# A change to a kernel

A Trainium2 kernel in raw Bass. Each change is traced through the code before it is run; then its result is given, and at the end why.

## The inputs

From the reference program:

~~~python
kernel_name = 'mk_perceiver_d1_seqx_r4_6d8b02'
~~~

The reference program's inputs, by name, type and shape:

~~~text
x: float32 [4, 256, 256]
ctx_768: float32 [4, 4096, 192]
L0_xattn_Wq: float32 [256, 256]
L0_xattn_bq: float32 [256]
L0_xattn_Wk: float32 [192, 256]
L0_xattn_bk: float32 [256]
L0_xattn_Wv: float32 [192, 256]
L0_xattn_bv: float32 [256]
L0_xattn_Wo: float32 [256, 256]
L0_xattn_bo: float32 [256]
L0_attn_Wk: float32 [256, 256]
L0_attn_Wq: float32 [256, 256]
L0_attn_Wv: float32 [256, 256]
L0_attn_Wo: float32 [256, 256]
L0_attn_bo: float32 [256]
L0_attn_kln_g: float32 [16]
L0_attn_kln_b: float32 [16]
L0_attn_qln_g: float32 [16]
L0_attn_qln_b: float32 [16]
L0_ffn_slot_init: float32 [64, 256]
L0_ffn_w1: float32 [512, 128]
L0_ffn_b1: float32 [128]
L0_ffn_w2: float32 [128, 64]
L0_ffn_b2: float32 [64]
L0_ffn_tau: float32 [1]
L0_ffn_Wih: float32 [768, 256]
L0_ffn_Whh: float32 [768, 256]
L0_ffn_bih: float32 [768]
L0_ffn_bhh: float32 [768]
L0_ffn_wq: float32 [256, 64]
L0_ffn_bq: float32 [64]
L0_ffn_wk: float32 [256, 64]
L0_ffn_bk: float32 [64]
L0_ffn_wv: float32 [256, 256]
L0_ffn_bv: float32 [256]
L0_ffn_ln_g: float32 [256]
L0_ffn_ln_b: float32 [256]
L0_ffn_wvp: float32 [256, 256]
L0_ffn_bvp: float32 [256]
L0_ffn_wo: float32 [256, 256]
L0_ffn_bo: float32 [256]
~~~

## The kernel

This version passes the check below. Parts that the changes do not touch are left out, as marked.

~~~python
from contextlib import ExitStack
import concourse.bass as bass
from concourse import mybir
ALU = mybir.AluOpType
ACT = mybir.ActivationFunctionType
F32 = mybir.dt.float32
BF16 = mybir.dt.bfloat16
I32 = mybir.dt.int32
AX = mybir.AxisListType
P = 128
B, T, D = 4, 256, 256
S, C = 4096, 192
H = 16
DH = D // H
NT = B * T // P
QT = T // P
NH = B * H
C2 = C - P
CH = 256
NCH = B * S // CH
KLEAD, VLEAD = 20, 17
ST = 16
LEAD = 4
CLIP = 10000.0
EPS = 1e-5
SL = 64
# ... lines 27 to 29 left out
def build(nc, a, out):
    with ExitStack() as ctx:
# ... lines 32 to 37 left out
        def sem(name):
            return ctx.enter_context(nc.semaphore(name))
        st = [psum(f"st{n}") for n in range(3)]
        mxb = [psum(f"mx{n}") for n in range(2)]
        acc = psum("acc")
        misc = psum("misc")
        kps = psum("kps")
# ... lines 45 to 49 left out
        o_sb = sb("o_sb", [P, B, QT, D])
# ... lines 51 to 53 left out
        prob = sb("prob", [P, 8, 512])
        vh = sb("vh", [P, 2, 32, 32])
        ctx4 = sb("ctx4", [P, 4, 2, CH])
        wk = sb("wk", [P, 2, D])
        wv = sb("wv", [P, 2, D])
        wq = sb("wq", [P, 2, D])
# ... lines 60 to 65 stand in the diff
        rowmax = sb("rowmax", [P, QT])
        shift = sb("shift", [P, QT])
        sres = sb("sres", [P, QT])
# ... lines 69 to 72 left out
        stats = sb("stats", [P, NT, 6])
        mv = sb("mv", [P, NT, 2])
        rstd = sb("rstd", [P, NT, 2])
# ... lines 76 to 80 left out
        epsc = sb("epsc", [P, 1])
# ... lines 82 to 93 left out
        bias = {}
# ... lines 95 to 100 left out
        late = v_sb[:, 0:32, :].rearrange("p t d -> p (t d)")
# ... lines 102 to 156 left out
        svo = fq[0:SL, 1024:2048].rearrange("p (b d) -> p b d", b=B)
        alphaT = qoT.rearrange("p g t -> p (g t)")[0:SL, 0:1024].rearrange("p (t q) -> p t q", t=NT)
# ... lines 159 to 165 left out
        q_sb = qw[:, 0:2048].rearrange("p (g t) -> p g t", g=2)
        qres = qw[:, 2048:4096].rearrange("p (g t) -> p g t", g=2)
        q1 = qw[:, 4096:5120].bitcast(BF16).rearrange("p (g t) -> p g t", g=2)
        q2 = qw[:, 5120:6144].bitcast(BF16).rearrange("p (g t) -> p g t", g=2)
        q3 = qw[:, 6144:7168].bitcast(BF16).rearrange("p (g t) -> p g t", g=2)
        kscr = nc.dram_tensor("kscr", [D, 3, B * S], BF16, kind="Internal").ap()
# ... lines 172 to 174 left out
        x_in, w_in, wq_in, bo_in, x_bias = (sem(n) for n in ("x_in", "w_in", "wq_in", "bo_in", "x_bias"))
        consts, rest_set = sem("consts"), sem("rest_set")
        ln_st, ln_ag, ln_sq, ln_rc, ln_xn = (sem(f"ln_{n}") for n in ("stats", "aggr", "sqrt", "recip", "out"))
        xnT_ps, xnT_act, xnT_dve = sem("xnT_ps"), sem("xnT_act"), sem("xnT_dve")
        q_ps, q_full, q_1, q_r1, q_2, q_3 = (sem(f"q_{n}") for n in ("ps", "full", "1", "r1", "2", "3"))
        qscr_w = sem("qscr_written")
        rows_set, ones_set = sem("rows_set"), sem("ones_set")
# ... lines 182 to 187 stand in the diff
        max_ps, max_red = sem("max_ps"), sem("max_red")
        m_row, m_clip, m_1, m_res, m_2, m_3 = (sem(f"m_{n}") for n in ("row", "clip", "1", "res", "2", "3"))
        shift_ps, shift_set, flag_abs, flag_set = (sem(n) for n in ("shift_ps", "shift_set", "flag_abs", "flag_set"))
        low_ps, low_set = sem("low_ps"), sem("low_set")
        st_ps, exp_done, clip_step, clip_done = (sem(n) for n in ("st_ps", "exp_done", "clip_step", "clip_done"))
        pv_done, acc_out, fin_ps, fin_rcp, head_out = (
            sem(n) for n in ("pv_done", "acc_out", "fin_ps", "fin_rcp", "head_out"))
        stored = sem("stored")
        rows_in, late_in, small_in = sem("rows_in"), sem("late_in"), sem("small_in")
        gb_ps, gb_out = sem("gb_ps"), sem("gb_out")
        out_ps, x_new = sem("out_ps"), sem("x_new")
        kq_ps, kq_sum, kq_c, kq_sq, kq_var, kq_sd, kq_rs, kq_n = (
            sem(f"kq_{n}") for n in ("ps", "sum", "centred", "square", "var", "sd", "rs", "normed"))
        v2_ps, v2_out = sem("v2_ps"), sem("v2_out")
        kqT_ps, kT_out, qT_out = sem("kqT_ps"), sem("kT_out"), sem("qT_out")
        v2_zero, a_ps, a_max, a_part, sel_set, shT_ps, shT_out, a_exp, p_used, o2_rc, o2_out = (
            sem(f"a_{n}") for n in ("zero", "ps", "max", "part", "sel", "shT_ps", "shT_out", "exp", "p_used",
                                    "o_recip", "o_out"))
        sm_out, cv_ps, cv_out, tau_out = (sem(n) for n in ("sm_out", "cv_ps", "cv_out", "tau_out"))
        h_ps, h_out, lg_ps, lg_out, l_top, l_rep, l_mask, l_sub, l_exp, l_sum, l_out = (
            sem(f"l_{n}") for n in ("h_ps", "h", "ps", "logits", "top", "replaced", "mask", "sub", "exp",
                                    "sum", "alpha"))
        si_ps, si_den, si_rc, si_out, siT_ps, siT_out = (
            sem(f"si_{n}") for n in ("ps", "den", "recip", "out", "T_ps", "T_out"))
        g_ps, g_rz, g_rh, g_sum, g_n, g_zd, g_new = (
            sem(f"g_{n}") for n in ("ps", "rz", "rh", "sum", "cand", "zdiff", "new"))
        snT_ps, snT_out, qk_ps, qk_out, v4_ps, v4_out = (
# ... lines 215 to 223 stand in the diff
        def wait(eng, s, value):
            if not (isinstance(value, int) and value <= 0):
                eng.wait_ge(s, value)
        def wait_alone(eng, s, value):
            wait(eng, s, value)
            if not isinstance(value, int):
                eng.sem_inc(passed[eng], 1)
        @block.sync
        def _(sp):
            def load_ctx(slot, c):
                src = a["ctxT"][bass.ds(c, 1), :, :].rearrange("o c t -> (o c) t")
                sp.dma_start(ctx4[:, slot, 0, :], src[0:P, :]).then_inc(ctx_in[slot], 16)
                sp.dma_start(ctx4[0:C2, slot, 1, :], src[P:C, :]).then_inc(ctx_in[slot], 16)
            for w, name, row in ((wk, "L0_xattn_Wk", "L0_xattn_bk"), (wv, "L0_xattn_Wv", "L0_xattn_bv")):
                sp.dma_start(w[:, 0, :], a[name][0:P, :]).then_inc(w_in, 16)
# ... lines 239 to 250 stand in the diff
                sp.dma_start(bo[:, n, :], a[name].rearrange("(o n) -> o n", o=1).to_broadcast([P, D])).then_inc(bo_in, 16)
            sp.wait_ge(ones_set, 1)
            for n in range(1, 4):
                sp.dma_start(kst[96:99, n, :], kst[96:99, 0, :]).then_inc(ones_set, 16)
            def write_k(par, c):
                wait_alone(sp, k_3, c + 1)
                for g in range(2):
                    sp.dma_start(kscr[g * P:(g + 1) * P, :, bass.ds(c * CH, CH)],
                                 kparts[:, par, g, :, :]).then_inc(kscr_w[par], 16)
            def load_stacks(b, h, slot):
                done = stacks_in[slot]
                rows, cols = bass.ds(h * DH, DH), bass.ds(b * S, S)
                sp.dma_start(kst[0:48, slot, :], kscr[rows, :, cols].rearrange("d r t -> (d r) t")).then_inc(done, 16)
                for n, r in enumerate((0, 1, 0)):
                    sp.dma_start(kst[48 + 16 * n:64 + 16 * n, slot, :],
                                 kscr[rows, r:r + 1, cols].rearrange("d r t -> (d r) t")).then_inc(done, 16)
                cols = bass.ds(b * T, T)
# ... lines 268 to 317 stand in the diff
                    if k_load:
                        load_ctx(u % 2, i + KLEAD + 2)
                    write_k(u % 2, i + KLEAD)
                if v_load:
                    wait_alone(sp, v_ps, i + VLEAD + 1)
# ... lines 323 to 328 stand in the diff
                sp.dma_start(slots[n * SL:(n + 1) * SL, :], a["L0_ffn_slot_init"]).then_inc(small_in, 16)
                sp.dma_start(slotT[:, :, n * SL:(n + 1) * SL],
                             a["ffn_slotT"].rearrange("(c p) s -> p c s", p=P)).then_inc(small_in, 16)
# ... lines 332 to 337 left out
            with sp.Fori(1, 10, 1) as it:
# ... lines 339 to 349 left out
            with sp.Fori(13, 15, 1) as it:
# ... lines 351 to 358 left out
        def _(pool):
# ... lines 360 to 392 left out
            def k_second(c, par):
                wait_alone(pool, k_r, c + 1)
                pool.tensor_copy(kparts[:, par, :, 1, :], kres[:, par, :, :]).then_inc(k_2, 1)
            def k_third(c, par):
                wait_alone(pool, k_2, c + 1)
                pool.tensor_tensor(kparts[:, par, :, 2, :], kres[:, par, :, :], kparts[:, par, :, 1, :],
                                   ALU.subtract).then_inc(k_3, 1)
            def add_bias(k):
                pool.wait_ge(ln_xn, NT * (k + 1))
                for n in range(4):
                    xs = x_sb[:, 2 * n:2 * n + 2, :]
                    pool.tensor_tensor(xs, xs, bo[:, k, :].unsqueeze(1).to_broadcast([P, 2, D]),
                                       ALU.add).then_inc(x_bias, 1)
# ... lines 406 to 414 stand in the diff
            pool.wait_ge(rest_set, 16)
            copy_vh(0, 0, 0, 0)
            def head(it, u, k_job, v_job, ahead):
# ... lines 418 to 420 left out
                with pool.If(clipping != 0):
                    with pool.Fori(0, ST // 8, 1) as half:
                        for s in range(8):
                            n = i * ST + half * 8 + s
                            p = prob[:, s, :].rearrange("p (n q) -> p n q", n=2)
# ... lines 426 to 430 left out
                            pool.tensor_tensor(p, p, bound, ALU.subtract).then_inc(clip_step, 1)
# ... lines 432 to 435 left out
                with pool.Else():
                    pool.sem_inc(clip_step, 3 * ST)
                    pool.sem_inc(clip_done, ST)
                if ahead:
                    wait_alone(pool, v_out, i + VLEAD if v_job else NCH)
# ... lines 441 to 463 left out
            for j in range(4):
                for part in range(3):
                    pool.wait_ge(sel_set, 1 + 3 * j + part)
                    pool.affine_select(out=sel, in_=sel, compare_op=ALU.not_equal, fill=1.0, base=-(32 * j + part),
# ... lines 468 to 470 left out
        def _(act):
            def norm_sd(k):
                act.wait_ge(ln_ag, NT * (k + 1))
                act.activation(rstd[:, :, 0], mv[:, :, 1], ACT.Sqrt, bias=epsc[:, :]).then_inc(ln_sq, 1)
            def turned(k):
                for n in range(2):
                    act.wait_ge(xnT_ps, 4 * k + n + 1)
                    act.activation(xnT[:, 0, n * 512:(n + 1) * 512], st[n][:, :], ACT.Copy).then_inc(xnT_act, 1)
            def k_first(c, par, before):
                wait(act, k_ps, c + 1)
                wait(act, kscr_w[par], 32 * before)
                act.activation(kparts[:, par, :, 0, :], kps[:, :].rearrange("p (g t) -> p g t", g=2),
                               ACT.Copy).then_inc(k_1, 1)
            def v_copy(bank, c):
# ... lines 485 to 511 stand in the diff
                    wait(act, st_ps, i * ST + s + 1)
                    if s % 2 == 0:
                        wait(act, pv_done, i * 8 + s // 2 - 3)
                    act.activation(prob[:, s % 8, :], st[bank_of[s]][:, :], ACT.Exp).then_inc(exp_done, 1)
                    if s == 1:
                        wait(act, low_ps, i + 1)
# ... lines 518 to 524 stand in the diff
            for u in range(4):
                head(0, u, True, u > 0)
            with act.Fori(1, 11, 1) as it:
# ... lines 528 to 531 left out
            with act.Fori(12, 16, 1) as it:
# ... lines 533 to 535 left out
            turned(1)
            norm_sd(1)
            turned(2)
# ... lines 539 to 559 left out
            for m in range(4):
                act.wait_ge(kqT_ps, 2 * m + 2)
                for e in range(2):
                    act.activation((qeT, qoT)[e][:, :, m * T:(m + 1) * T],
                                   (st[2], mxb[0])[m % 2][:, :].rearrange("p (g t) -> p g t", g=2), ACT.Identity,
                                   bias=gbp[:, 1 + e, 1:2], scale=gbp[:, 1 + e, 0:1]).then_inc(qT_out, 1)
# ... lines 566 to 581 left out
            turned(3)
            act.wait_ge(cv_out, 1)
            for n in range(2):
                act.wait_ge(h_ps, n + 1)
                act.activation(hT[:, n * 512:(n + 1) * 512], (mxb[1], acc)[n][:, :], ACT.Gelu,
                               bias=cvec[:, :]).then_inc(h_out, 1)
            act.wait_ge(l_sub, 1)
            act.activation(lexp, lsub, ACT.Exp).then_inc(l_exp, 1)
            for r in range(2):
                act.wait_ge(g_ps, r + 1)
                act.activation(rz[:, r, :], (mxb[0], misc)[r][:, :], ACT.Sigmoid).then_inc(g_rz, 1)
# ... lines 593 to 595 left out
            for n in range(2):
                act.wait_ge(alT_ps, n + 1)
                act.activation(alphaT[:, 4 * n:4 * n + 4, :].rearrange("p t q -> p (t q)"),
                               (acc, st[0])[n][0:SL, :], ACT.Copy).then_inc(alT_out, 1)
            for n in range(2):
                act.wait_ge(v4_ps, n + 1)
                act.activation(v4[:, 2 * n:2 * n + 2, :].rearrange("p b d -> p (b d)"),
# ... lines 603 to 610 stand in the diff
                               (mxb[1], acc)[n][0:SL, :], ACT.Copy).then_inc(svo_out, 1)
        @block.vector
        def _(dve):
            dve.memset(ctx4[C2:C2 + 1, :, 1, :], 1.0).then_inc(rows_set, 1)
# ... lines 615 to 618 left out
            def k_rest(c, par):
                wait(dve, k_1, c + 1)
                wait(dve, k_3, c - 1)
                dve.tensor_tensor(kres[:, par, :, :], kps[:, :].rearrange("p (g t) -> p g t", g=2),
                                  kparts[:, par, :, 0, :], ALU.subtract).then_inc(k_r, 1)
            def norm(k):
                for j in range(NT):
                    if k > 0 and j % 2 == 0:
                        dve.wait_ge(x_new, 4 * (k - 1) + j // 2 + 1)
                    dve.bn_stats(stats[:, j, :], x_sb[:, j, :]).then_inc(ln_st, 1)
                for j in range(NT):
                    dve.wait_ge(ln_st, NT * k + j + 1)
                    dve.bn_aggr(mv[:, j, :], stats[:, j, :]).then_inc(ln_ag, 1)
                dve.wait_ge(ln_sq, k + 1)
                dve.reciprocal(rstd[:, :, 1], rstd[:, :, 0]).then_inc(ln_rc, 1)
                dve.wait_ge(ln_rc, k + 1)
                for j in range(NT):
                    dve.tensor_scalar(xn[:, j, :], x_sb[:, j, :], mv[:, j, 0:1], rstd[:, j, 1:2],
                                      ALU.subtract, ALU.mult).then_inc(ln_xn, 1)
            def turned(k):
# ... lines 639 to 671 stand in the diff
                wait(dve, max_ps, j * ST + s + 1)
                dve.reduce_max(mxp[:, par, s // 8, s % 8:s % 8 + 1], mxb[s % 2][:, :], AX.X).then_inc(max_red, 1)
            def shift_step(j, slot, n):
                if n == 0:
                    wait(dve, max_red, (j + 1) * ST)
                    dve.reduce_max(rowmax[:, :], mxp[:, slot % 2, :, :], AX.X).then_inc(m_row, 1)
                elif n == 1:
                    wait(dve, m_row, j + 1)
                    dve.tensor_scalar(shift[:, :], rowmax[:, :], CLIP, -CLIP, ALU.min, ALU.max).then_inc(m_clip, 1)
                elif n == 2:
                    wait(dve, m_clip, j + 1)
                    wait(dve, shift_ps, j)
                    dve.tensor_scalar(sparts[:, :, 0], shift[:, :], -1.0, None, ALU.mult).then_inc(m_1, 1)
                elif n == 3:
                    wait(dve, m_1, j + 1)
                    dve.scalar_tensor_tensor(sres[:, :], shift[:, :], -1.0, sparts[:, :, 0],
                                             ALU.mult, ALU.subtract).then_inc(m_res, 1)
                elif n == 4:
                    wait(dve, m_res, j + 1)
                    dve.tensor_copy(sparts[:, :, 1], sres[:, :]).then_inc(m_2, 1)
                elif n == 5:
                    wait(dve, m_2, j + 1)
                    dve.tensor_tensor(sparts[:, :, 2], sres[:, :], sparts[:, :, 1], ALU.subtract).then_inc(m_3, 1)
                elif n == 6:
                    wait(dve, shift_ps, j + 1)
                    dve.tensor_copy(qst[96:99, slot, :], misc[96:99, 0:T]).then_inc(shift_set, 1)
                elif n == 7:
# ... lines 699 to 701 left out
            SHIFT_AT = {LEAD + n: n for n in range(6)} | {12: 6, 13: 7}
            def max_step(it, u, s, near, far):
                i = it * 4 + u
                if s < LEAD and near:
                    reduce_step(i + 1, (u + 1) % 2, s + ST - LEAD)
                elif s >= LEAD and far:
                    reduce_step(i + 2, u % 2, s - LEAD)
                if SHIFT_AT.get(s) is not None and near:
# ... lines 710 to 720 stand in the diff
            def normalise(i):
                wait(dve, fin_rcp, i + 1)
                dve.tensor_tensor(o_sb[:, bass.ds(i // H, 1), :, bass.ds(i % H * DH, DH)]
                                  .rearrange("p o q d -> p (o q) d"), done[:, :, 0:DH],
                                  rcp[:, :].unsqueeze(2).to_broadcast([P, QT, DH]), ALU.mult).then_inc(head_out, 1)
            done = misc[:, 0:64].rearrange("p (q d) -> p q d", q=2)
            def save_acc(i):
                wait(dve, pv_done, 8 * (i + 1))
                wait(dve, fin_ps, i)
                dve.tensor_copy(accs[:, :], acc[:, 0:T]).then_inc(acc_out, 1)
            def head(it, u, k_job, near, far):
# ... lines 732 to 734 left out
                wait(dve, clip_done, ST * i)
                dve.tensor_scalar(flag[96:97, :], flagf[96:97, :], NEAR, None, ALU.is_gt).then_inc(flag_set, 1)
                for s in range(ST):
# ... lines 738 to 740 left out
                    if s == 9 and k_job:
                        k_rest(i + KLEAD, u % 2)
                    if s == 7 and not first:
                        take_sums(i - 1)
                    if s == 8 and not first:
                        normalise(i - 1)
            for u in range(4):
                head(0, u, True, True, True)
            with dve.Fori(1, 11, 1) as it:
                for u in range(4):
                    head(it, u, True, True, True)
            with dve.Fori(11, 15, 1) as it:
                for u in range(4):
                    head(it, u, False, True, True)
# ... lines 755 to 766 left out
            four = (mxb[1], acc, misc, kps)
            turned(1)
# ... lines 769 to 771 left out
            dve.tensor_scalar(gbp[:, :, :].rearrange("p n k -> p (n k)"), misc[:, 0:6], D ** -0.25, None,
                              ALU.mult).then_inc(gb_out, 1)
            turned(2)
            ring = (st[0], st[1], st[2], mxb[0])
# ... lines 776 to 808 left out
            def a_maxima(n):
                b, r = n // 4, n % 4
                bank = (setB, setA)[n % 2]
# ... lines 812 to 815 left out
            def a_shift(b):
                tok = slice(2 * b, 2 * b + 2)
                part = [aparts[:, tok, :].rearrange("p t (j c) -> p (t j) c", j=4)[:, :, n:n + 10:3] for n in range(3)]
# ... lines 819 to 830 left out
            def a_norm(u):
                bank, inv = setA[:, u % 2, :], arcp[u % 2]
# ... lines 833 to 896 left out
            for r in range(2):
                dve.wait_ge(g_n, r + 1)
                dve.tensor_tensor(y[:, r, :], slots[:, :], cand[:, r, :], ALU.subtract).then_inc(g_zd, 1)
                dve.wait_ge(g_zd, 2 * r + 1)
                dve.tensor_tensor(y[:, r, :], y[:, r, :], rz[:, r, D:2 * D], ALU.mult).then_inc(g_zd, 1)
# ... lines 902 to 904 left out
            dve.tensor_copy(snT.rearrange("p c s -> p (c s)"), st[1][:, :]).then_inc(snT_out, 1)
            dve.wait_ge(qk_ps, 1)
            dve.tensor_scalar(qkT[:, 0, :], st[2][0:SL, 0:T], QS ** -0.5, None, ALU.mult).then_inc(qk_out, 1)
            dve.tensor_copy(qkT[:, 1, :], st[2][0:SL, T:2 * T]).then_inc(qk_out, 1)
            dve.wait_ge(c_ps, 1)
            sc = mxb[0][:, 0:2 * SL].rearrange("p (r s) -> p r s", r=2)
            dve.reduce_max(smx[:, :, 0], sc, AX.X).then_inc(c_max, 1)
            dve.wait_ge(c_max, 1)
            dve.tensor_tensor(att, sc, smx[:, :, 0:1].to_broadcast([P, 2, SL]), ALU.subtract).then_inc(c_sub, 1)
# ... lines 914 to 916 left out
            dve.reciprocal(smx[:, :, 2], smx[:, :, 1]).then_inc(c_sum, 1)
            dve.wait_ge(c_sum, 2)
            dve.tensor_tensor(att, att, smx[:, :, 2:3].to_broadcast([P, 2, SL]), ALU.mult).then_inc(c_out, 1)
            dve.wait_ge(cT_ps, 1)
            dve.tensor_copy(attT.rearrange("p r s -> p (r s)"), misc[0:SL, 0:2 * P]).then_inc(cT_out, 1)
            dve.wait_ge(cm_ps, 1)
            dve.wait_ge(g_new, 2)
# ... lines 924 to 938 stand in the diff
                                  ALU.mult, ALU.add).then_inc(yT_out, 1)
            dve.wait_ge(sv_ps, 1)
            for m in range(2):
                dve.tensor_scalar(svT[:, m, :], st[1][:, m * T:(m + 1) * T], colv[:, 2, m:m + 1], None,
                                  ALU.add).then_inc(sv_out, 1)
            add_out(2, (st[2], mxb[0], misc, kps))
        @block.tensor
        def _(pe):
            def turn(k, src, ready, per):
                for n in range(4):
                    c, half = n // 2, n % 2
                    bank = (st[0], st[1], st[2], mxb[0])[n]
                    for j in range(4):
                        t = half * 4 + j
                        if c == 0:
                            pe.wait_ge(ready, per(t))
                        tr = pe.matmul(bank[:, j * P:(j + 1) * P], src(t, c), ident[:, :], start=True, stop=True)
# ... lines 956 to 965 stand in the diff
            def project_v(bank, slot, t):
                for n in range(2):
                    rows = P if n == 0 else C2 + 1
                    mm = pe.matmul(bank[:, t * D:(t + 1) * D], ctx4[0:rows, slot, n, t * P:(t + 1) * P],
                                   wv[0:rows, n, :], start=(n == 0), stop=(n == 1))
                if t == 1:
                    mm.then_inc(v_ps, 1)
            def max_step(j, slot, s):
                qt, n = s // 8, s % 8
                wait(pe, max_red, j * ST + s - 1)
                pe.matmul(mxb[s % 2][:, :], qst[0:96, slot, qt * P:(qt + 1) * P],
                          kst[0:96, slot, n * 512:(n + 1) * 512], start=True, stop=True).then_inc(max_ps, 1)
            def max_ahead(it, u, s, near, far):
                i = it * 4 + u
                if s < LEAD and near:
                    max_step(i + 1, (u + 1) % 4, s + ST - LEAD)
                elif s >= LEAD and far:
                    if s == LEAD:
                        wait(pe, stacks_in[(u + 2) % 4], 128 * (it + (u + 2) // 4 + 1))
                    max_step(i + 2, (u + 2) % 4, s - LEAD)
                if s == 11 and near:
                    wait(pe, m_3, i + 2)
                    wait(pe, head_out, i)
                    wait(pe, low_set, i + 1)
                    for qt in range(QT):
# ... lines 991 to 1010 stand in the diff
            for n in range(4):
                g, half = n // 2, n % 2
                for c in range(2):
# ... lines 1014 to 1041 stand in the diff
                for r in range(4):
                    n = 4 * g + r
                    mm = pe.matmul(acc[32 * r:32 * r + 32, 0:T], vh[:, par, n, :],
                                   prob[:, (n // 2) % 8, (n % 2) * T:(n % 2 + 1) * T],
# ... lines 1046 to 1053 left out
            def head(it, u, k_job, v_job, near, far):
                i = it * 4 + u
                first = isinstance(it, int) and i == 0
                for s in range(ST):
                    if s == 0:
                        wait(pe, shift_set, i + 1)
                        wait(pe, exp_done, i * ST - 3)
                    elif s == 1:
                        wait(pe, exp_done, i * ST)
                    elif s >= 3:
                        wait(pe, exp_done, i * ST + (s - 2 if s < 15 else 14))
                    for n in range(2):
                        mm = pe.matmul(st[bank_of[s]][:, n * T:(n + 1) * T],
# ... lines 1067 to 1073 left out
                                  start=True, stop=True).then_inc(low_ps, 1)
                    if s == 1 and not first:
                        for g in (6, 7):
# ... lines 1077 to 1089 stand in the diff
                    if s in (5, 9, 13):
                        if s == 5:
                            wait(pe, vh_ready, i + 1)
# ... lines 1093 to 1101 left out
            with pe.Fori(1, 11, 1) as it:
# ... lines 1103 to 1106 left out
            with pe.Fori(12, 15, 1) as it:
# ... lines 1108 to 1153 left out
            for m in range(4):
                for which in range(2):
                    bank = ring[which * 2 + m % 2]
# ... lines 1157 to 1165 left out
            def a_scores(n):
                b, r = n // 4, n % 4
                g, e = r // 2, r % 2
                bank = (setB, setA)[n % 2]
# ... lines 1170 to 1297 left out
            for b in range(B):
                rows = slice((b % 2) * SL, (b % 2 + 1) * SL)
# ... lines 1300 to 1339 left out
            pe.wait_ge(alT_out, 2)
            for b in range(B):
                to = (mxb[1], acc)[b // 2][0:SL, (b % 2) * D:(b % 2 + 1) * D]
                for c in range(2):
                    pe.matmul(to, snT[:, c, b * SL:(b + 1) * SL], wt["L0_ffn_wv"][:, c, :], start=(c == 0), stop=False)
                mm = pe.matmul(to, ones[0:1, 0:SL], bias["L0_ffn_bv"], start=False, stop=True)
# ... lines 1346 to 1348 left out
            for b in range(B):
                mm = pe.matmul(mxb[0][(b % 2) * SL:(b % 2 + 1) * SL, (b // 2) * SL:(b // 2 + 1) * SL],
# ... lines 1351 to 1358 left out
            for b in range(B):
                mm = pe.matmul(kps[(b % 2) * SL:(b % 2 + 1) * SL, (b // 2) * D:(b // 2 + 1) * D],
                               attT[:, b // 2, (b % 2) * SL:(b % 2 + 1) * SL], v4[:, b, :], start=True, stop=True)
            mm.then_inc(cm_ps, 1)
            last = (st[2], mxb[0], misc, kps)
            for n in range(4):
# ... lines 1365 to 1371 stand in the diff
                                      ident[:, :])
            tr.then_inc(yT_ps, 1)
            pe.wait_ge(yT_out, 2)
            for m in range(2):
                for c in range(2):
                    mm = pe.matmul(st[1][:, m * T:(m + 1) * T], wt["L0_ffn_wvp"][:, c, m * P:(m + 1) * P],
                                   yT[:, c, :], start=(c == 0), stop=(c == 1))
            mm.then_inc(sv_ps, 1)
            pe.wait_ge(sv_out, 2)
            for b in range(B):
                to = (mxb[1], acc)[b // 2][0:SL, (b % 2) * D:(b % 2 + 1) * D]
# ... lines 1383 to 1385 left out
                if b % 2:
                    mm.then_inc(svo_ps, 1)
            for n in range(4):
                pe.wait_ge(svo_out, n // 2 + 1)
                for j in range(2):
                    t = 2 * n + j
                    to = last[n][:, j * D:(j + 1) * D]
                    if j == 1:
                        pe.matmul(to, ones[0:1, 0:P], bias["L0_ffn_bo"], start=True, stop=False)
                    mm = pe.matmul(to, alphaT[:, t, :], svo[:, n, :], start=False, stop=True)
# ... lines 1396 to 1417 left out
~~~

## The check

Each version is built for the chip and then run in the instruction-level simulator with its race detector on. The run must end, and the outputs must be finite and agree with the reference within bounds. A version can fail by a data race, a semaphore race, a deadlock, NaN or inf, wrong values, a read of memory that it has not written, or a refusal by the build. The simulator fills memory that was never written with NaN and refuses most reads of bytes that still belong to an earlier tile. The race detector takes semaphore waits and drains, with what follows from them, as order. Queue order serves between TensorE's matmuls and transposes, except in the row-tile case below; on another engine it does not order a compute instruction's write after an earlier compute instruction's read, whatever the distance. It also counts as data races, when nothing orders them, two engines on one PSUM bank and 32-partition quadrant, reads included; two matmuls from different row tiles of one tiling mode into one bank and quadrant; and two Pool instructions in which different Q7 cores both read or both write the same 16 partitions, the cores being counted from each operand's start partition. A wait on an engine's compute instruction covers its earlier compute instructions. Most reads of SBUF or PSUM bytes last written under another tensor's name are refused, padding included.

## Change 1, to the kernel above

~~~diff
--- before.py
+++ after.py
@@ -60,6 +60,12 @@
         bq = sb("bq", [P, 2])
         kparts = sb("kparts", [P, 2, 2, 3, CH], BF16)
         kres = sb("kres", [P, 2, 2, CH])
+        kspare = (prob[:, 5:8, :].rearrange("p n q -> p (n q)").bitcast(BF16)
+                  .rearrange("p (n g r t) -> p n g r t", n=2, g=2, r=3))
+        def early_parts(c):
+            return (kparts, kspare)[c % 4 // 2][:, c % 2, :, :, :]
+        def early_bank(c):
+            return (kps, acc)[c % 2]
         low = sb("low", [P, T])
         accs = sb("accs", [P, T])
         mxp = sb("mxp", [P, 2, QT, 8])
@@ -182,6 +188,7 @@
         ctx_in = [sem(f"ctx_in{n}") for n in range(4)]
         k_ps, k_1, k_r, k_2, k_3 = (sem(f"k_{n}") for n in ("ps", "1", "res", "2", "3"))
         kscr_w = [sem(f"k_written{n}") for n in range(2)]
+        spare_w = [sem(f"k_spare_written{n}") for n in range(2)]
         v_ps, v_out = sem("v_ps"), sem("v_out")
         stacks_in = [sem(f"stacks_in{n}") for n in range(4)]
         vh_ready = sem("vh_ready")
@@ -215,9 +222,8 @@
             sem(n) for n in ("snT_ps", "snT_out", "qk_ps", "qk_out", "v4_ps", "v4_out"))
         c_ps, c_max, c_sub, c_exp, c_sum, c_out, cT_ps, cT_out, cm_ps, y_out = (
             sem(f"c_{n}") for n in ("ps", "max", "sub", "exp", "sum", "att", "attT_ps", "attT", "comm", "y"))
-        y_st, y_ag, y_sd, y_rs, y_n, yT_ps, yT_out, sv_ps, sv_out, svo_ps, svo_out, alT_ps, alT_out = (
-            sem(f"y_{n}") for n in ("stats", "aggr", "sd", "recip", "normed", "T_ps", "T_out", "sv_ps", "sv",
-                                    "svo_ps", "svo", "alphaT_ps", "alphaT"))
+        yT_ps, yT_out, sv_ps, sv_out, svo_ps, svo_out, alT_ps, alT_out = (
+            sem(f"y_{n}") for n in ("T_ps", "T_out", "sv_ps", "sv", "svo_ps", "svo", "alphaT_ps", "alphaT"))
         bank_of = [s % 3 for s in range(15)] + [1]
         passed = {nc.sync: sem("sp_passed"), nc.gpsimd: sem("pool_passed")}
         block = ctx.enter_context(nc.Block())
@@ -239,12 +245,8 @@
                 sp.dma_start(w[0:C2, 1, :], a[name][P:C, :]).then_inc(w_in, 16)
                 sp.dma_start(w[C2:C2 + 1, 1, :], a[row].rearrange("(o n) -> o n", o=1)).then_inc(w_in, 16)
                 if w is wk:
-                    load_ctx(0, 0)
                     sp.dma_start(x_sb[:, :, :], a["x"].rearrange("b (q p) d -> p (b q) d", p=P)).then_inc(x_in, 16)
-            load_ctx(1, 1)
-            sp.dma_start(wq[:, :, :], a["L0_xattn_Wq"].rearrange("(c p) n -> p c n", p=P)).then_inc(wq_in, 16)
-            load_ctx(2, 2)
-            load_ctx(3, 3)
+                    sp.dma_start(wq[:, :, :], a["L0_xattn_Wq"].rearrange("(c p) n -> p c n", p=P)).then_inc(wq_in, 16)
             with nc.allow_non_contiguous_dma("256 biases onto partitions"):
                 sp.dma_start(bq[:, :], a["L0_xattn_bq"].rearrange("(g p) -> p g", p=P)).then_inc(wq_in, 16)
             for n, name in enumerate(("L0_xattn_bo", "L0_attn_bo")):
@@ -268,50 +270,44 @@
                 sp.dma_start(qst[0:48, slot, :], qscr1[rows, :, cols].rearrange("d r t -> (d r) t")).then_inc(done, 16)
                 for n, scr in enumerate((qscr2, qscr2, qscr3)):
                     sp.dma_start(qst[48 + 16 * n:64 + 16 * n, slot, :], scr[rows, cols]).then_inc(done, 16)
-            def early_job(c, slot):
-                wait_alone(sp, v_ps, c + 1)
-                load_ctx(slot, c + 4)
-                write_k(slot % 2, c)
-            for c in range(4):
-                early_job(c, c)
+            def write_early(c):
+                sp.wait_ge(k_3, c + 1)
+                for g in range(2):
+                    sp.dma_start(kscr[g * P:(g + 1) * P, :, c * CH:(c + 1) * CH],
+                                 early_parts(c)[:, g, :, :]).then_inc((kscr_w, spare_w)[c % 4 // 2][c % 2], 16)
+            for c in range(6):
+                write_early(c)
             sp.wait_ge(q_1, 1)
             for g in range(2):
                 for r in range(3):
                     sp.dma_start(qscr1[g * P:(g + 1) * P, r, :], q1[:, g, :]).then_inc(qscr_w, 16)
+            for c in range(6, 9):
+                write_early(c)
             sp.wait_ge(q_2, 1)
             for g in range(2):
                 sp.dma_start(qscr2[g * P:(g + 1) * P, :], q2[:, g, :]).then_inc(qscr_w, 16)
+            for c in range(9, 12):
+                write_early(c)
             sp.wait_ge(q_3, 1)
             for g in range(2):
                 sp.dma_start(qscr3[g * P:(g + 1) * P, :], q3[:, g, :]).then_inc(qscr_w, 16)
-            with sp.Fori(1, 4, 1) as n:
-                for c in range(4):
-                    early_job(4 * n + c, c)
+            for c in range(12, 16):
+                write_early(c)
             sp.wait_ge(qscr_w, 160)
             for n in range(2):
-                sp.wait_ge(kscr_w[n], 32 * 8)
-            load_stacks(0, 0, 0)
-            sp.wait_ge(v_ps, 17)
-            load_ctx(0, KLEAD)
-            write_k(0, 16)
-            sp.wait_ge(k_ps, 18)
-            load_ctx(1, KLEAD + 1)
-            write_k(1, 17)
-            load_stacks(0, 1, 1)
-            sp.wait_ge(k_ps, 19)
-            load_ctx(2, VLEAD + 1)
-            write_k(0, 18)
-            sp.wait_ge(k_ps, 20)
-            load_ctx(3, VLEAD)
-            write_k(1, 19)
-            load_stacks(0, 2, 2)
+                sp.wait_ge(kscr_w[n], 32 * 4)
+                sp.wait_ge(spare_w[n], 32 * 4)
+            for j in range(3):
+                load_stacks(0, j, j)
+            for c in range(16, KLEAD):
+                write_early(c)
             def head(it, u, k_job, v_job, k_load, v_load, ahead):
                 i = it * 4 + u
                 if ahead:
                     j = i + 3
                     wait_alone(sp, st_ps, ST * i)
-                    wait_alone(sp, kscr_w[0], 32 * (it * 2 + 10 + u // 2) if k_job else 16 * NCH)
-                    wait_alone(sp, kscr_w[1], 32 * (it * 2 + 9 + u % 2 + u // 2) if k_job else 16 * NCH)
+                    wait_alone(sp, kscr_w[0], 32 * (it * 2 + 5 + u // 2) if k_job else 32 * 27)
+                    wait_alone(sp, kscr_w[1], 32 * (it * 2 + 4 + u % 2 + u // 2) if k_job else 32 * 27)
                     load_stacks(j // H, j % H, (u + 3) % 4)
                 if k_job:
                     wait_alone(sp, k_ps, i + KLEAD + 1)
@@ -323,6 +319,8 @@
                     load_ctx(2 + (u + 1) % 2, i + VLEAD + 2)
             for u in range(4):
                 head(0, u, True, True, True, True, True)
+            for n in range(2):
+                sp.wait_ge(spare_w[n], 32 * 5)
             for name, row in bias.items():
                 sp.dma_start(row, a[name].rearrange("(o n) -> o n", o=1)).then_inc(rows_in, 16)
             for n in range(2):
@@ -406,9 +404,10 @@
             def copy_vh(slot, half, h, i):
                 pool.tensor_copy(vh[:, slot, :, 0:DH],
                                  v_sb[:, bass.ds(half * 32, 32), bass.ds(h * DH, DH)]).then_inc(vh_ready, 1)
-            with pool.Fori(0, KLEAD // 2, 1) as n:
-                k_third(2 * n, 0)
-                k_third(2 * n + 1, 1)
+            for c in range(KLEAD):
+                pool.wait_ge(k_2, c + 1)
+                pool.tensor_tensor(early_parts(c)[:, :, 2, :], kres[:, c % 2, :, :], early_parts(c)[:, :, 1, :],
+                                   ALU.subtract).then_inc(k_3, 1)
             pool.wait_ge(bo_in, 32)
             add_bias(0)
             pool.wait_ge(v_out, VLEAD)
@@ -485,27 +484,37 @@
                 wait(act, v_ps, c + 1)
                 act.activation(v_sb[:, bass.ds((c * 2) % 64, 2), :].rearrange("p n d -> p (n d)"),
                                bank[:, :], ACT.Copy).then_inc(v_out, 1)
-            k_first(0, 0, 0)
-            v_copy(mxb[1], 0)
+            def load_early(slot, c):
+                act.dma_start(ctx4[:, slot, 0, :], a["ctxT"][c, 0:P, :]).then_inc(ctx_in[slot], 16)
+                act.dma_start(ctx4[0:C2, slot, 1, :], a["ctxT"][c, P:C, :]).then_inc(ctx_in[slot], 16)
+            def early_first(c):
+                act.wait_ge(k_ps, c + 1)
+                if c >= 4:
+                    act.wait_ge((kscr_w, spare_w)[c % 4 // 2][c % 2], 32 * (c // 4))
+                act.activation(early_parts(c)[:, :, 0, :], early_bank(c)[:, :].rearrange("p (g t) -> p g t", g=2),
+                               ACT.Copy).then_inc(k_1, 1)
+            for c in range(4):
+                load_early(c, c)
             act.wait_ge(consts, 11)
             norm_sd(0)
-            k_first(1, 1, 0)
-            v_copy(mxb[1], 1)
-            turned(0)
-            act.wait_ge(q_full, 4)
-            act.activation(q1, q_sb, ACT.Copy).then_inc(q_1, 1)
-            for c in range(2, 4):
-                k_first(c, c % 2, c // 2)
-                v_copy(mxb[1], c)
-            with act.Fori(1, 4, 1) as n:
-                for u in range(4):
-                    k_first(n * 4 + u, u % 2, n * 2 + u // 2)
-                    v_copy(mxb[1], n * 4 + u)
-            k_first(16, 0, 8)
+            for c in range(16):
+                early_first(c)
+                load_early(c % 4, (c + 4) % 16)
+                if c == 3:
+                    turned(0)
+                if c == 5:
+                    act.wait_ge(q_full, 4)
+                    act.activation(q1, q_sb, ACT.Copy).then_inc(q_1, 1)
+            for c in range(16):
+                v_copy(st[c % 2], c)
+                load_early(c % 4, c + 4 if c < 12 else 16 + c - 12)
+            early_first(16)
             act.wait_ge(qscr_w, 160)
-            v_copy(mxb[1], 16)
+            v_copy(st[0], 16)
+            load_early(0, KLEAD)
             for c in range(17, KLEAD):
-                k_first(c, c % 2, c // 2)
+                early_first(c)
+                load_early(c - 16, (KLEAD + 1, VLEAD + 1, VLEAD)[c - 17])
             def head(it, u, k_job, v_before):
                 i = it * 4 + u
                 for s in range(ST):
@@ -518,7 +527,7 @@
                         wait(act, clip_done, ST * i)
                         act.activation(low[:, :], misc[:, 0:T], ACT.Exp, bias=negclip[:, :]).then_inc(low_set, 1)
                     if s == 8 and k_job:
-                        k_first(i + KLEAD, u % 2, it * 2 + u // 2 + KLEAD // 2)
+                        k_first(i + KLEAD, u % 2, it * 2 + u // 2 + 5)
                     if s == 0 and v_before:
                         wait(act, vh_ready, i)
                         v_copy(kps, i - 1 + VLEAD)
@@ -603,8 +612,8 @@
                                (mxb[1], acc)[n][0:SL, :], ACT.Copy).then_inc(v4_out, 1)
             act.wait_ge(c_sub, 1)
             act.activation(att, att, ACT.Exp).then_inc(c_exp, 1)
-            act.wait_ge(y_ag, 2)
-            act.activation(rstd[:, 0:2, 0], mv[:, 0:2, 1], ACT.Sqrt, bias=epsc[:, :]).then_inc(y_sd, 1)
+            act.wait_ge(ln_ag, 3 * NT + 2)
+            act.activation(rstd[:, 0:2, 0], mv[:, 0:2, 1], ACT.Sqrt, bias=epsc[:, :]).then_inc(ln_sq, 1)
             for n in range(2):
                 act.wait_ge(svo_ps, n + 1)
                 act.activation(svo[:, 2 * n:2 * n + 2, :].rearrange("p b d -> p (b d)"),
@@ -639,33 +648,40 @@
                 for n in range(2):
                     dve.wait_ge(xnT_ps, 4 * k + n + 3)
                     dve.tensor_copy(xnT[:, 1, n * 512:(n + 1) * 512], (st[2], mxb[0])[n][:, :]).then_inc(xnT_dve, 1)
-            def early_rest(c, par):
-                k_rest(c, par)
-                wait(dve, k_r, c + 1)
-                dve.tensor_copy(kparts[:, par, :, 1, :], kres[:, par, :, :]).then_inc(k_2, 1)
+            def early_rest(c):
+                wait(dve, k_1, c + 1)
+                wait(dve, k_3, c - 1)
+                dve.tensor_tensor(kres[:, c % 2, :, :], early_bank(c)[:, :].rearrange("p (g t) -> p g t", g=2),
+                                  early_parts(c)[:, :, 0, :], ALU.subtract).then_inc(k_r, 1)
+                dve.wait_ge(k_r, c + 1)
+                dve.tensor_copy(early_parts(c)[:, :, 1, :], kres[:, c % 2, :, :]).then_inc(k_2, 1)
             dve.wait_ge(x_in, 16)
-            early_rest(0, 0)
             norm(0)
-            early_rest(1, 1)
+            for c in range(4):
+                early_rest(c)
             turned(0)
+            early_rest(4)
             dve.wait_ge(wq_in, 32)
             for n in range(4):
                 g, half = n // 2, n % 2
                 dve.wait_ge(q_ps, n + 1)
                 dve.tensor_scalar(q_sb[:, g, half * 512:(half + 1) * 512], (st[0], st[1], st[2], mxb[0])[n][:, :],
                                   bq[:, g:g + 1], DH ** -0.5, ALU.add, ALU.mult).then_inc(q_full, 1)
+            for c in range(5, 7):
+                early_rest(c)
             dve.wait_ge(q_1, 1)
             dve.wait_ge(q_full, 4)
             dve.tensor_tensor(qres, q_sb, q1, ALU.subtract).then_inc(q_r1, 1)
-            early_rest(2, 0)
+            for c in range(7, 9):
+                early_rest(c)
             dve.wait_ge(q_r1, 1)
             dve.tensor_copy(q2, qres).then_inc(q_2, 1)
-            early_rest(3, 1)
+            for c in range(9, 11):
+                early_rest(c)
             dve.wait_ge(q_2, 1)
             dve.tensor_tensor(q3, qres, q2, ALU.subtract).then_inc(q_3, 1)
-            with dve.Fori(2, KLEAD // 2 - 1, 1) as n:
-                early_rest(2 * n, 0)
-                early_rest(2 * n + 1, 1)
+            for c in range(11, 16):
+                early_rest(c)
             def reduce_step(j, par, s):
                 if s == 0:
                     wait(dve, m_row, j - 1)
@@ -710,11 +726,10 @@
                     shift_step(i + 1, (u + 1) % 4, SHIFT_AT[s])
             for s in range(ST - LEAD):
                 reduce_step(0, 0, s)
-            early_rest(18, 0)
             for s in range(ST):
                 max_step(-1, 3, s, True, True)
-                if s == 3:
-                    early_rest(19, 1)
+                if s >= 9 and s % 2:
+                    early_rest(16 + (s - 9) // 2)
             def take_sums(i):
                 wait(dve, fin_ps, i + 1)
                 dve.reciprocal(rcp[:, :], done[:, :, DH]).then_inc(fin_rcp, 1)
@@ -924,15 +939,15 @@
             dve.tensor_tensor(y, snew, kps[:, :].rearrange("p (r d) -> p r d", r=2), ALU.add).then_inc(y_out, 1)
             dve.wait_ge(y_out, 1)
             for r in range(2):
-                dve.bn_stats(stats[:, r, :], y[:, r, :]).then_inc(y_st, 1)
-                dve.wait_ge(y_st, r + 1)
-                dve.bn_aggr(mv[:, r, :], stats[:, r, :]).then_inc(y_ag, 1)
-            dve.wait_ge(y_sd, 1)
-            dve.reciprocal(rstd[:, 0:2, 1], rstd[:, 0:2, 0]).then_inc(y_rs, 1)
-            dve.wait_ge(y_rs, 1)
+                dve.bn_stats(stats[:, r, :], y[:, r, :]).then_inc(ln_st, 1)
+                dve.wait_ge(ln_st, 3 * NT + r + 1)
+                dve.bn_aggr(mv[:, r, :], stats[:, r, :]).then_inc(ln_ag, 1)
+            dve.wait_ge(ln_sq, 4)
+            dve.reciprocal(rstd[:, 0:2, 1], rstd[:, 0:2, 0]).then_inc(ln_rc, 1)
+            dve.wait_ge(ln_rc, 4)
             for r in range(2):
                 dve.tensor_scalar(y[:, r, :], y[:, r, :], mv[:, r, 0:1], rstd[:, r, 1:2],
-                                  ALU.subtract, ALU.mult).then_inc(y_n, 1)
+                                  ALU.subtract, ALU.mult).then_inc(ln_xn, 1)
             dve.wait_ge(yT_ps, 1)
             for c in range(2):
                 dve.tensor_scalar(yT[:, c, :], st[0][:, c * T:(c + 1) * T], colv[:, 0, c:c + 1], colv[:, 1, c:c + 1],
@@ -956,10 +971,10 @@
                     tr.then_inc(xnT_ps, 1)
             def normed(t, c):
                 return xn[:, t, c * P:(c + 1) * P]
-            def project_k(slot, g):
+            def project_k(bank, slot, g):
                 for n in range(2):
                     rows = P if n == 0 else C2 + 1
-                    mm = pe.matmul(kps[:, g * CH:(g + 1) * CH], wk[0:rows, n, g * P:(g + 1) * P],
+                    mm = pe.matmul(bank[:, g * CH:(g + 1) * CH], wk[0:rows, n, g * P:(g + 1) * P],
                                    ctx4[0:rows, slot, n, :], start=(n == 0), stop=(n == 1))
                 if g == 1:
                     mm.then_inc(k_ps, 1)
@@ -991,20 +1006,27 @@
                         mm = pe.matmul(misc[96:99, qt * P:(qt + 1) * P], sparts[:, qt, :], identb[:, :],
                                        start=True, stop=True)
                     mm.then_inc(shift_ps, 1)
-            def early_job(c, round_, slot):
-                wait(pe, ctx_in[slot], 32 * round_ + 32)
-                wait(pe, k_r, c)
-                for g in range(2):
-                    project_k(slot, g)
-                wait(pe, v_out, c)
-                for t in range(2):
-                    project_v(mxb[1], slot, t)
+            def early_k(c, g):
+                if g == 0:
+                    pe.wait_ge(ctx_in[c % 4], 32 * (c // 4 + 1 if c < 16 else 9))
+                    if c >= 2:
+                        pe.wait_ge(k_r, c - 1)
+                project_k(early_bank(c), c % 4, g)
+            def early_v(c, t):
+                if t == 0:
+                    pe.wait_ge(ctx_in[c % 4], 32 * (c // 4 + 5))
+                    if c >= 2:
+                        pe.wait_ge(v_out, c - 1)
+                project_v(st[c % 2], c % 4, t)
             pe.wait_ge(rows_set, 3)
             pe.wait_ge(w_in, 16 * 6)
-            early_job(0, 0, 0)
-            early_job(1, 0, 1)
+            for c in range(4):
+                for g in range(2):
+                    early_k(c, g)
             pe.wait_ge(consts, 11)
             turn(0, normed, ln_xn, lambda t: t + 1)
+            for g in range(2):
+                early_k(4, g)
             pe.wait_ge(xnT_act, 2)
             pe.wait_ge(xnT_dve, 2)
             pe.wait_ge(wq_in, 32)
@@ -1014,28 +1036,26 @@
                     mm = pe.matmul((st[0], st[1], st[2], mxb[0])[n][:, :], wq[:, c, g * P:(g + 1) * P],
                                    xnT[:, c, half * 512:(half + 1) * 512], start=(c == 0), stop=(c == 1))
                 mm.then_inc(q_ps, 1)
-            early_job(2, 0, 2)
-            early_job(3, 0, 3)
-            with pe.Fori(1, 4, 1) as n:
-                for u in range(4):
-                    early_job(4 * n + u, n, u)
-            early_job(16, 4, 0)
-            def late_k(c):
-                pe.wait_ge(ctx_in[c % 4], 32 * 5)
-                pe.wait_ge(k_r, c)
+            for c in range(5, 16):
                 for g in range(2):
-                    project_k(c % 4, g)
-            late_k(17)
+                    early_k(c, g)
             pe.wait_ge(q_full, 4)
+            for c in range(7):
+                for t in range(2):
+                    early_v(c, t)
             pe.wait_ge(stacks_in[0], 128)
-            pe.wait_ge(v_out, VLEAD)
+            late = [(early_v, c, t) for c in range(7, 16) for t in range(2)]
+            late += [(early_k, 16, 0), (early_k, 16, 1), (early_v, 16, 0), (early_v, 16, 1)]
+            late += [(early_k, c, g) for c in range(17, KLEAD) for g in range(2)]
             for s in range(ST - LEAD):
                 max_step(0, 0, s)
-            late_k(18)
+                job, c, part = late[s]
+                job(c, part)
             for s in range(ST):
                 max_ahead(-1, 3, s, True, True)
-                if s == 3:
-                    late_k(19)
+                job, c, part = late[ST - LEAD + s]
+                job(c, part)
+            pe.wait_ge(v_out, VLEAD)
             def pv_group(i, par, g):
                 wait(pe, exp_done, i * ST + 2 * g + 2)
                 wait(pe, clip_done, i * ST + 2 * g + 2)
@@ -1077,13 +1097,13 @@
                             pv_group(i - 1, (u + 1) % 2, g)
                     if s in (3, 7) and k_job:
                         if s == 3:
-                            wait(pe, ctx_in[u % 2], 32 * (it * 2 + u // 2 + 6))
+                            wait(pe, ctx_in[u % 2], 32 * (it * 2 + u // 2 + 10))
                             wait(pe, k_r, i + KLEAD)
                             wait(pe, v_out, i + VLEAD)
-                        project_k(u % 2, (s - 3) // 4)
+                        project_k(kps, u % 2, (s - 3) // 4)
                     if s in (11, 15) and v_job:
                         if s == 11:
-                            wait(pe, ctx_in[2 + (u + 1) % 2], 32 * (it * 2 + u // 2 + 6))
+                            wait(pe, ctx_in[2 + (u + 1) % 2], 32 * (it * 2 + u // 2 + 10))
                             wait(pe, k_r, i + KLEAD + 1 if k_job else NCH)
                             wait(pe, v_out, i + VLEAD)
                         project_v(kps, 2 + (u + 1) % 2, (s - 11) // 4)
@@ -1365,7 +1385,7 @@
                 if n == 3:
                     pe.wait_ge(y_out, 1)
                 pe.matmul(last[n][:, 0:D], ones[0:1, 0:P], bias["L0_ffn_bo"], start=True, stop=False)
-            pe.wait_ge(y_n, 2)
+            pe.wait_ge(ln_xn, 3 * NT + 2)
             for c in range(2):
                 for r in range(2):
                     tr = pe.transpose(st[0][:, (c * 2 + r) * P:(c * 2 + r + 1) * P], y[:, r, c * P:(c + 1) * P],
~~~

### Trace

Step 1. Hunks in order.
- Buffers: `kspare` is a bf16 view of `prob[:, 5:8, :]`. `early_parts(c)` alternates `kparts`, `kparts`, `kspare`, `kspare`; `early_bank(c)` alternates `kps`, `acc`.
- Semaphores: `spare_w[2]` is added; `y_st`, `y_ag`, `y_sd`, `y_rs`, `y_n` become `ln_*`.
- SP: early context loads leave this queue; `write_early` replaces `early_job`; stack waits and head counts change; a `spare_w` wait is added after the first four heads.
- Pool: an unrolled third-part loop into `early_parts`.
- ACT: `load_early`, `early_first`, V copies from `st[0]`/`st[1]`; the head count base becomes 5.
- DVE: `early_rest` reordered. PE: K first, V second, `late` jobs mixed into the max steps; head `ctx_in` counts move from 6 to 10.
- Tail: the slot norm uses `ln_*` at 3*NT.

Step 2. Shape of `kspare`. Three rows of 512 fp32 give 1536 words, 3072 bf16, and 2*2*3*256 = 3072. Half n=0 covers `prob` row 5 and the first half of row 6; half n=1 covers the rest of 6 and row 7. The tensor name stays `prob`, so the rule about another tensor's name is not met. The bf16 outputs lie in SBUF and ACT, DVE and Pool may write them.

Step 3. Do the context counts agree? Slot 0 is loaded with chunks 0, 4, 8, 12 for K, then 0, 4, 8, 12 for V, then 16: nine rounds. `early_k` waits 32*(c//4+1), `early_v` 32*(c//4+5), so early_v(0) waits 160 and early_k(16) waits 288. Then `load_early(0, KLEAD)` is round 10, and c=17, 18, 19 load 21, 18, 17 into slots 1, 2, 3. Head 0 waits 32*10 on slot 0 and on slot 3; head 1 on slots 1 and 2. Each reload follows `k_ps` or `v_ps` for the last reader. The counts match.

Step 4. Deadlock in the start? early_first(4) needs `kscr_w[0]` 32, from write_early(0), which needs only `k_3` 1. ACT takes q1 after chunk 5; DVE's four `q_full` steps come before early_rest(5), so ACT's wait is met. DVE waits `q_1` after chunk 6, and early_first(6) follows q1. SP waits `q_2` after write 8, and DVE emits q2 after chunk 8. write_early(11) comes after nothing later than q_2, and DVE's q3 comes before early_rest(11). No cycle appears.

Step 5. Late jobs. `late` has 18 + 4 + 6 = 28 entries for 12 + 16 steps. Chunk 16's K is at s=6, 7; chunk 17 at s=10, 11; 18 at 12, 13; 19 at 14, 15. DVE runs early_rest(16..19) at s=9, 11, 13, 15. early_k(18) at s=12 needs `k_r` 17, given at DVE s=9; early_k(19) at s=14 needs 18, given at DVE s=11, whose bank is filled by PE s=11. This flows.

Step 6. PSUM banks. V chunks reuse `st[0]`, `st[1]` after `q_full` 4 and then after `v_out` c-1. Chunk 19 sits in `acc`; head 0 at s=3 waits `k_r` 20, which follows DVE's read and, through `k_1`, ACT's, before the first PV group. `pe.wait_ge(v_out, VLEAD)` closes chunk 16's V in `st[0]`. No bank conflict is seen.

Step 7. Reuse inside `early_parts`. early_first(c) for c >= 4 waits 32*(c//4) on the semaphore of its own buffer. For c=18 that is `spare_w[0]` at 128, covering chunks 2, 6, 10, 14. Nothing here covers the write of chunk 18 itself, the fifth, which reaches 160; likewise chunk 19 on `spare_w[1]`.

Step 8. Who next overwrites those bytes? ACT's head 0 runs `act.activation(prob[:, s % 8, :], ..., ACT.Exp)`. At s=5 it writes `prob[:, 5, :]`, the first two thirds of `kspare` half 0, at s=6 and 7 the rest. SP's write_early(18) reads half 0 by DMA and write_early(19) reads half 1. Is there a wait on 160 before exp s=5?

ACT's printed waits for i=0 up to s=5 are `st_ps` 6, `pv_done` at non-positive values (skipped), `low_ps` 1 and `clip_done` 0 (skipped). `k_first(i + KLEAD, ...)` comes at s=8, after the writes, and waits `kscr_w`, a different semaphore, which counts `kparts` writes.

Step 9. Is there an indirect order through PE? Before the scores of s=5, PE has waited `k_r` 20 (at s=3), `v_out` 17, `shift_set` 1 and, in `max_ahead` at s=4, `stacks_in[2]` 128. The three `load_stacks` calls are issued before write_early(16), so `stacks_in[2]` says nothing of chunks 18 and 19. `k_r` 20 comes from early_rest(19), whose wait is `k_3` 18, that is, chunks up to 17. Chunk 18's third part needs `k_3` 19, and the SP store waits `k_3` 19 before it is even issued. `vh_ready`, which would follow Pool's loop, is waited by PE at s=5 after that step's score matmul, and it would cover Pool only.

So not merely the DMA's read but also Pool's `ALU.subtract` into `early_parts(18)[:, :, 2, :]` is unordered with exp s=5 on the printed lines. Some PE lines of the head are left out, so Pool's part is less firm. The DMA part does not depend on them: only DMA completion can release the bytes, and the sole waits at 160 are SP's `sp.wait_ge(spare_w[n], 32 * 5)`, after SP's four heads. SP's head 0 itself needs `k_ps` 21 and later heads need `st_ps`, so that wait comes well after exp s=5.

Step 10. Could a later DMA's semaphore cover it? Not in time: the first later stack waited for, `stacks_in[3]`, is consumed in head 1.

Step 11. Remaining places. Head `kscr_w` counts: chunk 20 reuses `kparts[:, 0]` after chunks 0, 4, 8, 12, 16, five writes, and the base is 5. The final 27 is 5 early plus 22 head writes per parity. Stack loads for batch 0 wait 4 on all four semaphores, all 16 chunks. Chunks 18 and 19 belong to batch 1, read only after SP's 160 wait. The `ln_*` tail continues from 24 if three norms precede; the norm calls after the first are left out.

Step 12. Weighing: counts, banks and loop orders hold. The borrowed rows of `prob` are given back with no wait on ACT for the last two spare stores. The race detector works by order and not by timing, so the store of chunk 18 or 19 against the Exp into rows 5 to 7 of head 0 is expected to be reported as a data race. Wrong values could follow only if the Exp won in time; the race is the first expected failure.

Verdict before the run: it fails with a data race (chance of passing: 5 in 100).

### Result

The version failed with a data race.

~~~text
RaceCondition: Single-core race (core 0)
WRITE(prob) without proper synchronization with prior op READ(prob) which is Pool instruction #51, but this WRITE is only synchronized with Pool instructions through #50.
Prior Instruction I-1130 :  PL TensorTensor wait:S[k_2]>=19 out=[dt.bfloat16@prob_set+5632:[[8192, 128], [768, 2], [1, 256]]] in=[dt.float32@kres_set:[[1024, 128], [1, 512]], dt.bfloat16@prob_set+5376:[[8192, 128], [768, 2], [1, 256]]] op=AluOpType.subtract  update:S[k_3]++1
Current Instruction I-5848 : ACT Activation wait:S[st_ps]>=6 out=[dt.float32@prob_set+2560:[[4096, 128], [1, 512]]] in=[dt.float32@st2_set:[[512, 128], [1, 512]], 0, 1, 0] func=ActivationFunctionType.Exp  update:S[exp_done]++1
~~~

## Trying a fix

Steps 8 and 9 found this. Pool #51 is the k_3 subtract for chunk 18, reading `prob` at bf16 offset 5376; ACT's Exp at fp32 offset 2560, row 5, has only `st_ps` 6. ACT needs `spare_w[0]` at 160 before row 5 and `spare_w[1]` before row 6.

~~~diff
--- before.py
+++ after.py
@@ -522,4 +522,6 @@
                     if s % 2 == 0:
                         wait(act, pv_done, i * 8 + s // 2 - 3)
+                    if s in (5, 6) and isinstance(it, int) and i == 0:
+                        act.wait_ge(spare_w[s - 5], 32 * 5)
                     act.activation(prob[:, s % 8, :], st[bank_of[s]][:, :], ACT.Exp).then_inc(exp_done, 1)
                     if s == 1:
~~~

Each store is issued after `k_3` 19 or 20, so its completion covers Pool, DVE and the DMA read. Row 6 holds parts of both halves, and by s=6 both waits have passed; row 7 follows. SP issues both stores before its heads, from jobs that precede every engine's head 0, so no cycle appears. The remaining risk is a second fault hidden by this one, most likely in left-out tail lines behind the `ln_*` counts. Chance of passing: 83 in 100.

The patched version passed the check.

The run confirms that nothing else fails the check once ACT waits for both spare stores; the patched version was not run on a chip. It cures the fault: each store follows its chunk's subtract, so completion releases the bytes from Pool and the DMA alike. It gives up the overlap of those stores with head 0's Exps from s=5 on. The forecast's worry about the `ln_*` counts, a guess at left-out lines, did not come true.

## Why change 1 failed

The rule comes from the check's text and the message: an overwrite needs semaphore order after another engine's read. Before the change the K parts were in `kparts` alone, so head 0's first Exps had no K work on `prob` to wait for. The Trainium skill's architecture page calls unsynchronised access by independent engines a real hazard, so a chip could store wrong K parts; it was not run there.

The trace in hindsight. The forecast of a data race was right. Step 9 decided it: `k_r` 20 leads only to `k_3` 18, which leaves chunk 18's subtract unordered with the Exp at s=5.

Step 12 misnames the reported pair: "the store of chunk 18 or 19 against the Exp". The message names Pool's read of part 1, with no DMA. Step 9 had that instruction but quoted its write into part 2 and called it "less firm" because head lines on PE are left out; the result settles that doubt. The store was unordered as well, and the patched version waits for it.

The other counts hold on recount, among them 28 late jobs, context round 10 and the fifth spare store at 160. Step 11's 24 rests on norm calls that are left out. The trace named no second fault, and the patched version showed none.

To carry over. When early work borrows rows of a buffer that a later loop overwrites, follow the overwriting engine's waits back to every read and write of the last chunk in each borrowed part, compute and DMA alike, since a reuse wait inside the early loop stops short of the last round.
